# A change to a kernel

A Trainium2 kernel in raw Bass. Each change is traced through the code before it is run; then its result is given, and at the end why.

## The kernel

This version passes the check below. Lines that stand in the diff are not repeated here, as marked.

~~~python
from contextlib import ExitStack
import concourse.bass as bass
from concourse import mybir
F32 = mybir.dt.float32
I32 = mybir.dt.int32
U32 = mybir.dt.uint32
ALU = mybir.AluOpType
ACT = mybir.ActivationFunctionType
AX = mybir.AxisListType
# ... lines 10 to 16 stand in the diff
def din_attention(nc, ids, mask, target, emb, w1a, b1a, w2a, b2a, w1p, b1p, w2p, b2p, out):
    B, T = ids.shape
# ... lines 19 to 27 stand in the diff
        def psum(name, shape):
            return ctx.enter_context(nc.psum_tensor(name, shape, F32))
        def sem(name):
            return ctx.enter_context(nc.semaphore(name))
        raw_ids = sb("raw_ids", [P, G, T], I32)
        keys = sb("keys", [P, G, T])
        raw_target = sb("raw_target", [P, G], I32)
# ... lines 35 to 55 stand in the diff
        ident = sb("ident", [P, P])
        w_feat = sb("w_feat", [P, H])
        w_diff = sb("w_diff", [D, H])
        w_target = sb("w_target", [D, H])
        wp_feat = sb("wp_feat", [P, H])
        wp_diff = sb("wp_diff", [D, H])
        wp_target = sb("wp_target", [D, H])
        w2a_row = sb("w2a_row", [P, H])
        w2p_sb = sb("w2p_sb", [H, 1])
        b1a_row = sb("b1a_row", [P, H])
        b1p_sb = sb("b1p_sb", [H, 1])
        b2a_sb = sb("b2a_sb", [P, 1])
        b2p_sb = sb("b2p_sb", [1, 1])
        t_rows = sb("t_rows", [P, G, D])
        t_cols = sb("t_cols", [D, G, P])
        c_row = sb("c_row", [P, G, H])
        idx = sb("idx", [P, BLOCK], U32)
        hist = sb("hist", [P, RING, CHUNK + 1, 2, D])
        neg_score = sb("neg_score", [P, RING, CHUNK + 1])
        prob = sb("prob", [P, RING, CHUNK + 1])
        count = sb("count", [P, RING, CHUNK + 1])
        prob_sum = sb("prob_sum", [P, CHUNK + 1])
        weighted = sb("weighted", [P, CHUNK + 1, D])
        feat = sb("feat", [P, 2, HALF, P])
        hidden = sb("hidden", [P, 2, HALF, H])
        relu_w2 = sb("relu_w2", [P, CHUNK, H])
        neg_dot = sb("neg_dot", [P, RING, CHUNK])
        denom = sb("denom", [P, 1])
        inv = sb("inv", [P, 1])
        user = sb("user", [P, 2, D])
        user_feat = sb("user_feat", [P, P])
        user_relu = sb("user_relu", [H, P])
        logits = sb("logits", [1, B])
        ps_h = psum("ps_h", [P, 2, HALF, P])
        ps_hidden = psum("ps_hidden", [P, 2, HALF, H])
# ... lines 91 to 101 stand in the diff
        target_idx_ready, targets_gathered = sem("target_idx_ready"), sem("targets_gathered")
        weights_folded, targets_transposed = sem("weights_folded"), sem("targets_transposed")
        t_cols_ready, c_row_product = sem("t_cols_ready"), sem("c_row_product")
        c_row_ready, constants_ready, state_loaded = sem("c_row_ready"), sem("constants_ready"), sem("state_loaded")
        waited = sem("waited")
        idx_staged = sem("idx_staged")
        gathered = [sem(f"gathered{s}") for s in range(RING)]
        product_ready = sem("product_ready")
        h_transposed, feat_ready, hidden_product = sem("h_transposed"), sem("feat_ready"), sem("hidden_product")
        hidden_ready, dots_ready, w2a_negated = sem("hidden_ready"), sem("dots_ready"), sem("w2a_negated")
        neg_score_ready, max_ready, probs_ready = sem("neg_score_ready"), sem("max_ready"), sem("probs_ready")
        weighted_ready, sums_ready, denom_ready = sem("weighted_ready"), sem("sums_ready"), sem("denom_ready")
        user_ready, user_transposed, user_feat_ready = sem("user_ready"), sem("user_transposed"), sem("user_feat_ready")
        pred_product, pred_relu_ready, logit_product = sem("pred_product"), sem("pred_relu_ready"), sem("logit_product")
# ... lines 116 to 128 stand in the diff
                sp.dma_start(target_w[:, :], w1[D:2 * D, :]).then_inc(weights_in, 16)
                sp.dma_start(diff_w[:, :], w1[2 * D:3 * D, :]).then_inc(weights_in, 16)
                sp.dma_start(feat_w[D:2 * D, :], w1[3 * D:4 * D, :]).then_inc(weights_in, 16)
            sp.dma_start(w2a_row[:, :], w2a.rearrange("h a -> a h").broadcast_to([P, H])).then_inc(weights_in, 16)
            sp.dma_start(w2p_sb[:, :], w2p).then_inc(weights_in, 16)
            sp.dma_start(b1a_row[:, :], b1a.rearrange("(a h) -> a h", a=1).broadcast_to([P, H])
                         ).then_inc(weights_in, 16)
            sp.dma_start(b1p_sb[:, :], b1p.rearrange("(h a) -> h a", a=1)).then_inc(weights_in, 16)
# ... lines 137 to 145 stand in the diff
        def _(pool):
            nc.gpsimd.memset(ones[:, :], 1.0).then_inc(ident_ready, 1)
            nc.gpsimd.memset(ident[:, :], 0.0).then_inc(zeroed, 1)
            pool.wait_ge(zeroed, 1)
            nc.gpsimd.affine_select(out=ident[:, :], in_=ident[:, :], compare_op=ALU.not_equal, fill=1.0,
                                    base=0, pattern=[[-1, P]], channel_multiplier=1).then_inc(ident_ready, 1)
            pool.wait_ge(target_idx_ready, 1)
            for g in range(G):
                pool.indirect_dma_start(t_rows[:, g, :], None, emb,
                                        bass.IndirectOffsetOnAxis(target_idx[:, g:g + 1], 0)
                                        ).then_inc(targets_gathered, 16)
            def gathers(k):
                for s in range(RING):
                    pool.wait_ge(idx_staged, k * RING + (s + 1))
                    pool.sem_inc(waited)
                    for j in range(CHUNK):
                        col = s * CHUNK + j
# ... lines 163 to 175 stand in the diff
            pe.wait_ge(targets_gathered, 16 * G)
            for g in range(G):
                last = nc.tensor.transpose(ps_misc[0:D, g * P:(g + 1) * P], t_rows[:, g, :], ident[:, :])
            last.then_inc(targets_transposed, 1)
            pe.wait_ge(weights_folded, 4)
            pe.wait_ge(t_cols_ready, 1)
            for g in range(G):
                last = nc.tensor.matmul(ps_pred[:, g * H:(g + 1) * H], t_cols[:, g, :], w_target[:, :],
# ... lines 184 to 193 stand in the diff
                for s in range(RING):
                    pe.wait_ge(gathered[s], (k + 1) * (16 * CHUNK))
                    pe.wait_ge(product_ready, k * RING + (s + 1))
                    for half in range(2):
                        q = 2 * s + half
                        if q >= 2:
                            pe.wait_ge(feat_ready, first + (q - 1))
                        for j in range(HALF):
                            last = nc.tensor.transpose(
                                ps_h[:, half, j, :],
                                hist[:, s, half * HALF + j, :, :].rearrange("p a d -> p (a d)"), ident[:, :])
                        last.then_inc(h_transposed, 1)
                    for half in range(2):
                        q = 2 * s + half
                        pe.wait_ge(feat_ready, first + (q + 1))
                        if q >= 2:
                            pe.wait_ge(hidden_ready, first + (q - 1))
                        for j in range(HALF):
                            last = nc.tensor.matmul(ps_hidden[:, half, j, :], feat[:, half, j, :], w_feat[:, :],
                                                    start=True, stop=True)
                        last.then_inc(hidden_product, 1)
                pe.wait_ge(user_ready, (k + 1) * 2)
                nc.tensor.transpose(ps_misc[:, 0:P], user[:, :, :].rearrange("p a d -> p (a d)"), ident[:, :]
                                    ).then_inc(user_transposed, 1)
                nc.tensor.matmul(ps_pred[:, 0:P], wp_target[:, :],
                                 t_cols[:, bass.ds(g, 1), :].rearrange("d a p -> d (a p)"), start=True, stop=False)
                pe.wait_ge(user_feat_ready, k + 1)
                nc.tensor.matmul(ps_pred[:, 0:P], wp_feat[:, :], user_feat[:, :],
                                 start=False, stop=True).then_inc(pred_product, 1)
# ... lines 223 to 238 stand in the diff
                    act.wait_ge(max_ready, k * RING + (s + 1))
                    nc.scalar.activation(prob[:, s, :], neg_score[:, s, :], ACT.Exp, scale=-1.0,
                                         bias=neg_score[:, (s + 1) % RING, CHUNK:CHUNK + 1]
                                         ).then_inc(probs_ready, 1)
                def features(q):
                    act.wait_ge(h_transposed, first + (q + 1))
                    if q >= 2:
                        act.wait_ge(hidden_product, first + (q - 1))
                    nc.scalar.copy(feat[:, q % 2, :, :], ps_h[:, q % 2, :, :]).then_inc(feat_ready, 1)
                features(0)
# ... lines 249 to 271 stand in the diff
            nc.vector.tensor_scalar(wrap_target[:, :], raw_target[:, :], 0, V, ALU.is_lt, ALU.mult
                                    ).then_inc(target_clamp, 1)
            dve.wait_ge(target_clamp, 1)
            nc.vector.tensor_tensor(wrap_target[:, :], wrap_target[:, :], raw_target[:, :], ALU.add
                                    ).then_inc(target_clamp, 1)
            dve.wait_ge(target_clamp, 2)
            nc.vector.tensor_scalar(target_idx[:, :], wrap_target[:, :], 0, V - 1, ALU.max, ALU.min
                                    ).then_inc(target_idx_ready, 1)
            flat_keys = keys[:, :, :].rearrange("p g t -> p (g t)")
            flat_ids = raw_ids[:, :, :].rearrange("p g t -> p (g t)")
            flat_mask = mask_u8[:, :, :].rearrange("p g t -> p (g t)")
            def make_keys(lo, hi, before):
                part = slice(lo * T, hi * T)
                nc.vector.tensor_scalar(flat_keys[:, part], flat_ids[:, part], 0, -V, ALU.is_lt, ALU.mult
                                        ).then_inc(keys_step, 1)
                dve.wait_ge(keys_step, before + 1)
                nc.vector.scalar_tensor_tensor(out=flat_keys[:, part], in0=flat_ids[:, part], scalar=-1.0,
                                               in1=flat_keys[:, part], op0=ALU.mult, op1=ALU.add
                                               ).then_inc(keys_step, 1)
                dve.wait_ge(keys_step, before + 2)
                nc.vector.tensor_scalar(flat_keys[:, part], flat_keys[:, part], 0, -(V - 1), ALU.min, ALU.max
                                        ).then_inc(keys_step, 1)
                dve.wait_ge(keys_step, before + 3)
                nc.vector.scalar_tensor_tensor(out=flat_keys[:, part], in0=flat_keys[:, part], scalar=float(V),
# ... lines 296 to 358 stand in the diff
                                        ).then_inc(weights_folded, 1)
                nc.vector.tensor_tensor(target_w[:, :], target_w[:, :], diff_w[:, :], ALU.subtract
                                        ).then_inc(weights_folded, 1)
            nc.vector.tensor_scalar(w2a_row[:, :], w2a_row[:, :], -1.0, None, ALU.mult).then_inc(w2a_negated, 1)
# ... lines 363 to 387 stand in the diff
                                      ).then_inc(state_loaded, 1)
                nc.vector.tensor_copy(neg_score[:, 0, CHUNK:CHUNK + 1], saved_neg_max[:, bass.ds(g, 1)]
                                      ).then_inc(state_loaded, 1)
                def products(s):
                    dve.wait_ge(gathered[s], (k + 1) * (16 * CHUNK))
                    nc.vector.tensor_tensor(hist[:, s, 0:CHUNK, 1, :], hist[:, s, 0:CHUNK, 0, :],
                                            t_rows[:, bass.ds(g, 1), :].broadcast_to([P, CHUNK, D]),
                                            ALU.mult).then_inc(product_ready, 1)
                def half_scores(q):
                    half, slot = q % 2, q * HALF % CHUNK
                    dve.wait_ge(hidden_product, first + (q + 1))
                    nc.vector.tensor_tensor(hidden[:, half, :, :], ps_hidden[:, half, :, :],
                                            c_row[:, bass.ds(g, 1), :].broadcast_to([P, HALF, H]), ALU.add
                                            ).then_inc(hidden_ready, 1)
                    dve.wait_ge(hidden_ready, first + (q + 1))
                    for j in range(HALF):
                        last = nc.vector.scalar_tensor_tensor(
                            out=relu_w2[:, slot + j, :], in0=hidden[:, half, j, :], scalar=0.0,
                            in1=w2a_row[:, :], op0=ALU.max, op1=ALU.mult,
                            accum_out=neg_dot[:, q // 2, slot + j:slot + j + 1])
                    last.then_inc(dots_ready, 1)
                def maximum(s):
# ... lines 410 to 418 stand in the diff
                def running_sums(s):
                    dve.wait_ge(probs_ready, chunks + (s + 1))
                    nc.vector.tensor_tensor(prob[:, s, 0:CHUNK], prob[:, s, 0:CHUNK],
                                            multiplicity[:, bass.ds(k * BLOCK + s * CHUNK, CHUNK)], ALU.mult
                                            ).then_inc(prob_counted, 1)
                    dve.wait_ge(prob_counted, chunks + (s + 1))
                    nc.vector.tensor_tensor(weighted[:, :, :], hist[:, s, :, 0, :],
                                            prob[:, s, :].unsqueeze(2).broadcast_to([P, CHUNK + 1, D]), ALU.mult
                                            ).then_inc(weighted_ready, 1)
                    nc.vector.tensor_tensor_reduce(
                        out=prob_sum[:, :], in0=prob[:, s, :], in1=count[:, s, :], scale=1.0, scalar=0.0,
                        op0=ALU.mult, op1=ALU.add,
                        accum_out=count[:, (s + 1) % RING, CHUNK:CHUNK + 1]).then_inc(sums_ready, 1)
                    dve.wait_ge(weighted_ready, chunks + (s + 1))
# ... lines 433 to 450 stand in the diff
                nc.vector.reciprocal(inv[:, :], denom[:, :]).then_inc(denom_ready, 1)
                dve.wait_ge(denom_ready, k * 2 + 2)
                nc.vector.tensor_scalar(user[:, 0, :], hist[:, 0, CHUNK, 0, :], inv[:, 0:1], None, ALU.mult
                                        ).then_inc(user_ready, 1)
                dve.wait_ge(user_ready, k * 2 + 1)
                nc.vector.tensor_tensor(user[:, 1, :], user[:, 0, :],
                                        t_rows[:, bass.ds(g, 1), :].rearrange("p a d -> p (a d)"), ALU.mult
                                        ).then_inc(user_ready, 1)
                nc.vector.tensor_copy(saved_sum[:, bass.ds(g, 1), :].rearrange("p a d -> p (a d)"),
                                      hist[:, 0, CHUNK, 0, :]).then_inc(state_saved, 1)
                nc.vector.tensor_copy(saved_count[:, bass.ds(g, 1)], count[:, 0, CHUNK:CHUNK + 1]
# ... lines 462 to 486 stand in the diff
    from concourse import mybir as mb
    from concourse.bass_utils import run_bass_kernel_spmd
    nc = bacc.Bacc("TRN2", target_bir_lowering=False, num_devices=1)
    order = ["r_history_ids", "r_history_mask", "r_target_ids", "L0_rec_emb", "L0_rec_W1a", "L0_rec_b1a",
             "L0_rec_W2a", "L0_rec_b2a", "L0_rec_W1p", "L0_rec_b1p", "L0_rec_W2p", "L0_rec_b2p"]
    arrays, args = {}, []
    for name in order:
        a = np.ascontiguousarray(inputs[name])
        if name == "r_target_ids":
            a = np.ascontiguousarray(a.reshape(-1, P).T)
        arrays[name] = a
        args.append(nc.dram_tensor(name, a.shape, mb.dt.from_np(a.dtype), kind="ExternalInput").ap())
    out = nc.dram_tensor("logits_out", (inputs["r_target_ids"].shape[0],), mb.dt.float32,
                         kind="ExternalOutput").ap()
    din_attention(nc, *args, out)
    r = run_bass_kernel_spmd(nc, [arrays], core_ids=[0])
    return r.results[0]["logits_out"]
~~~

## The check

Each version is built for the chip and then run in the instruction-level simulator with its race detector on. The run must end, and the outputs must be finite and agree with the reference within bounds. A version can fail by a data race, a semaphore race, a deadlock, NaN or inf, wrong values, a read of memory that it has not written, or a refusal by the build. The simulator fills memory that was never written with NaN and refuses most reads of bytes that still belong to an earlier tile.

## Change 1, to the kernel above

~~~diff
--- before.py
+++ after.py
@@ -10,7 +10,7 @@
 P = 128
 CHUNK = 8
 HALF = 4
-RING = 5
+RING = 4
 BLOCK = RING * CHUNK
 NEG_MASK = -3e38
 NEG_START = -1e37
@@ -19,9 +19,9 @@
     V, D = emb.shape
     H = w1a.shape[1]
     G = B // P
-    N = T // BLOCK
+    N = -(-T // BLOCK)
     K = G * N
-    assert B == G * P and T == N * BLOCK and 2 * D == P and H == P
+    assert B == G * P and 2 * D == P and H == P and T % 2 == 0 and RING % 2 == 0
     with ExitStack() as ctx:
         def sb(name, shape, dt=F32):
             return ctx.enter_context(nc.sbuf_tensor(name, shape, dt))
@@ -35,21 +35,19 @@
         wrap_target = sb("wrap_target", [P, G])
         target_idx = sb("target_idx", [P, G], U32)
         mask_u8 = sb("mask_u8", [P, G, T], mybir.dt.uint8)
-        left = sb("left", [P, T])
-        is_last = sb("is_last", [P, T])
-        top = sb("top", [P, CHUNK])
-        top_is_last = sb("top_is_last", [P, CHUNK])
-        copies_left = sb("copies_left", [P, 1])
-        copies_top = sb("copies_top", [P, 1])
-        neg_key = sb("neg_key", [P, CHUNK])
-        list_key = sb("list_key", [P, K * BLOCK])
-        list_more = sb("list_more", [P, K * RING])
-        row_idx = sb("row_idx", [P, (K + 1) * BLOCK], U32)
-        multiplicity = sb("multiplicity", [P, K * BLOCK])
-        neg_bias = sb("neg_bias", [P, K * BLOCK])
+        left = sb("left", [P, 2, T])
+        top = sb("top", [P, 2, CHUNK])
+        half_less_last = sb("half_less_last", [P, 2])
+        signs = sb("signs", [P, 2, T])
+        table_size = sb("table_size", [P, CHUNK])
+        list_key = sb("list_key", [P, (K + 1) * BLOCK])
+        sign_sum = sb("sign_sum", [P, (K + 1) * RING])
+        copies = sb("copies", [P, RING])
+        multiplicity = sb("multiplicity", [P, (K + 1) * BLOCK])
+        neg_bias = sb("neg_bias", [P, (K + 1) * BLOCK])
         most_left = sb("most_left", [P, 1])
         ones = sb("ones", [P, 1])
-        more_left = sb("more_left", [1, 1], I32)
+        more_left = sb("more_left", [1, N + 1], I32)
         saved_sum = sb("saved_sum", [P, G, D])
         saved_count = sb("saved_count", [P, G])
         saved_neg_max = sb("saved_neg_max", [P, G])
@@ -91,11 +89,12 @@
         ps_misc = psum("ps_misc", [P, 512])
         ps_pred = psum("ps_pred", [P, 512])
         keys_step, keys_copied = sem("keys_step"), sem("keys_copied")
-        top_ready, removed, round_parts = sem("top_ready"), sem("removed"), sem("round_parts")
-        listed, lists_step, keys_kept = sem("listed"), sem("lists_step"), sem("keys_kept")
+        top_ready, last_ready, removed = sem("top_ready"), sem("last_ready"), sem("removed")
+        counted, lists_step, keys_kept = sem("counted"), sem("lists_step"), sem("keys_kept")
         left_max, left_sum, more_left_ready = sem("left_max"), sem("left_sum"), sem("more_left_ready")
-        rest_staged, prob_counted, state_saved = sem("rest_staged"), sem("prob_counted"), sem("state_saved")
-        ids_in, target_in, mask_in = sem("ids_in"), sem("target_in"), sem("mask_in")
+        prob_counted, state_saved = sem("prob_counted"), sem("state_saved")
+        target_in = sem("target_in")
+        ids_in, mask_in = [sem("ids_in0"), sem("ids_in1")], [sem("mask_in0"), sem("mask_in1")]
         weights_in, out_stored = sem("weights_in"), sem("out_stored")
         zeroed, ident_ready = sem("zeroed"), sem("ident_ready")
         target_clamp = sem("target_clamp")
@@ -116,13 +115,25 @@
         logits_ready = sem("logits_ready")
         WEIGHT_LOADS = 14
         block = ctx.enter_context(nc.Block())
-        def needs_rest(engine):
-            return engine.value_load(more_left[0:1, 0:1], min_val=0, max_val=1) != 0
+        def needed(engine, level):
+            return engine.value_load(more_left[0:1, bass.ds(level, 1)], min_val=0, max_val=1) != 0
+        def further_levels(engine, compute):
+            engine.wait_ge(more_left_ready, 1)
+            with engine.If(needed(engine, 1)):
+                with engine.Fori(1, N) as i:
+                    with engine.If(needed(engine, i)):
+                        compute(i)
+                        engine.wait_ge(more_left_ready, i + 1)
+                        engine.sem_inc(waited)
         @block.sync
         def _(sp):
             sp.dma_start(raw_target[:, :], target).then_inc(target_in, 16)
-            sp.dma_start(raw_ids[:, :, :], ids.rearrange("(g p) t -> p g t", p=P)).then_inc(ids_in, 16)
-            sp.dma_start(mask_u8[:, :, :], mask.rearrange("(g p) t -> p g t", p=P)).then_inc(mask_in, 16)
+            for n, (lo, hi) in enumerate(((0, 1), (1, G))):
+                rows = slice(lo * P, hi * P)
+                sp.dma_start(raw_ids[:, lo:hi, :], ids[rows, :].rearrange("(g p) t -> p g t", p=P)
+                             ).then_inc(ids_in[n], 16)
+                sp.dma_start(mask_u8[:, lo:hi, :], mask[rows, :].rearrange("(g p) t -> p g t", p=P)
+                             ).then_inc(mask_in[n], 16)
             for w1, feat_w, diff_w, target_w in ((w1a, w_feat, w_diff, w_target),
                                                  (w1p, wp_feat, wp_diff, wp_target)):
                 sp.dma_start(feat_w[0:D, :], w1[0:D, :]).then_inc(weights_in, 16)
@@ -137,9 +148,7 @@
             sp.dma_start(b2a_sb[:, :], b2a.rearrange("(h a) -> h a", a=1).broadcast_to([P, 1])).then_inc(weights_in, 16)
             sp.dma_start(b2p_sb[:, :], b2p.rearrange("(h a) -> h a", a=1)).then_inc(weights_in, 16)
             sp.wait_ge(logits_ready, G)
-            sp.wait_ge(more_left_ready, 1)
-            with sp.If(needs_rest(sp)):
-                sp.wait_ge(logits_ready, K)
+            further_levels(sp, lambda i: sp.wait_ge(logits_ready, (i + 1) * G))
             sp.dma_start(out.rearrange("(a b) -> a b", a=1), logits[:, :]).then_inc(out_stored, 16)
             sp.wait_ge(out_stored, 16)
         @block.gpsimd
@@ -163,13 +172,11 @@
                         pool.indirect_dma_start(hist[:, s, j, 0, :], None, emb,
                                                 bass.IndirectOffsetOnAxis(idx[:, col:col + 1], 0)
                                                 ).then_inc(gathered[s], 16)
-            with pool.Fori(0, G) as k:
-                gathers(k)
-            pool.wait_ge(more_left_ready, 1)
-            with pool.If(needs_rest(pool)):
-                pool.wait_ge(rest_staged, 1)
-                with pool.Fori(G, K) as k:
-                    gathers(k)
+            def level(i):
+                with pool.Fori(0, G) as g:
+                    gathers(i * G + g)
+            level(0)
+            further_levels(pool, level)
         @block.tensor
         def _(pe):
             pe.wait_ge(ident_ready, 2)
@@ -184,10 +191,6 @@
                                         start=True, stop=True)
             last.then_inc(c_row_product, 1)
             pe.wait_ge(t_cols_ready, 1)
-            pe.wait_ge(left_max, 1)
-            nc.tensor.matmul(ps_misc[0:1, 0:1], most_left[:, :], ones[:, :], start=True, stop=True
-                             ).then_inc(left_sum, 1)
-            pe.wait_ge(more_left_ready, 1)
             pe.wait_ge(c_row_ready, 1)
             def chunks_of(k, g):
                 first = k * (2 * RING)
@@ -223,16 +226,26 @@
                 pe.wait_ge(pred_relu_ready, k + 1)
                 nc.tensor.matmul(ps_misc[0:1, P:2 * P], w2p_sb[:, :], user_relu[:, :],
                                  start=True, stop=True).then_inc(logit_product, 1)
-            def rest():
-                with pe.Fori(1, N) as i:
-                    with pe.Fori(0, G) as g:
-                        chunks_of(i * G + g, g)
-            with pe.Fori(0, G) as g:
-                chunks_of(g, g)
-            with pe.If(needs_rest(pe)):
-                rest()
+            def level(i):
+                with pe.Fori(0, G - 1) as g:
+                    chunks_of(i * G + g, g)
+                pe.wait_ge(left_max, i + 1)
+                nc.tensor.matmul(ps_misc[0:1, 0:1], most_left[:, :], ones[:, :], start=True, stop=True
+                                 ).then_inc(left_sum, 1)
+                pe.wait_ge(more_left_ready, i + 1)
+                chunks_of(i * G + (G - 1), G - 1)
+            level(0)
+            further_levels(pe, level)
         @block.scalar
         def _(act):
+            def list_entries(k, s):
+                r, half = k * RING + s, s % 2
+                act.wait_ge(top_ready, r + 1)
+                nc.scalar.copy(list_key[:, bass.ds(k * BLOCK + s * CHUNK, CHUNK)], top[:, half, :]
+                               ).then_inc(counted, 1)
+                act.wait_ge(last_ready, r + 1)
+                nc.scalar.activation(signs[:, half, :], left[:, half, :], ACT.Sign, bias=half_less_last[:, half:half + 1],
+                                     accum_out=sign_sum[:, bass.ds(k * RING + s, 1)]).then_inc(counted, 1)
             def chunks_of(k, g):
                 first = k * (2 * RING)
                 def probs(s):
@@ -249,23 +262,25 @@
                 for s in range(RING):
                     features(2 * s + 1)
                     if s + 1 < RING:
+                        list_entries(k + 1, s)
                         features(2 * s + 2)
                     probs(s)
                 act.wait_ge(user_transposed, k + 1)
                 nc.scalar.copy(user_feat[:, :], ps_misc[:, 0:P]).then_inc(user_feat_ready, 1)
+                list_entries(k + 1, RING - 1)
                 act.wait_ge(pred_product, k + 1)
                 nc.scalar.activation(user_relu[:, :], ps_pred[:, 0:P], ACT.Relu,
                                      bias=b1p_sb[:, 0:1]).then_inc(pred_relu_ready, 1)
                 act.wait_ge(logit_product, k + 1)
                 nc.scalar.activation(logits[0:1, bass.ds(g * P, P)], ps_misc[0:1, P:2 * P], ACT.Identity,
                                      bias=b2p_sb[0:1, 0:1]).then_inc(logits_ready, 1)
-            with act.Fori(0, G) as g:
-                chunks_of(g, g)
-            act.wait_ge(more_left_ready, 1)
-            with act.If(needs_rest(act)):
-                with act.Fori(1, N) as i:
-                    with act.Fori(0, G) as g:
-                        chunks_of(i * G + g, g)
+            def level(i):
+                with act.Fori(0, G) as g:
+                    chunks_of(i * G + g, g)
+            for s in range(RING):
+                list_entries(0, s)
+            level(0)
+            further_levels(act, level)
         @block.vector
         def _(dve):
             dve.wait_ge(target_in, 16)
@@ -296,63 +311,54 @@
                                                in1=flat_mask[:, part], op0=ALU.add, op1=ALU.mult
                                                ).then_inc(keys_step, 1)
                 dve.wait_ge(keys_step, before + 4)
-            def one_round(r, chunk):
-                nc.vector.max(top[:, :], left[:, :]).then_inc(top_ready, 1)
+            def list_round(k, s):
+                r, half, other = k * RING + s, s % 2, (s + 1) % 2
+                nc.vector.max(top[:, half, :], left[:, half, :]).then_inc(top_ready, 1)
                 dve.wait_ge(top_ready, r + 1)
-                last = top[:, CHUNK - 1:CHUNK]
-                nc.vector.tensor_scalar(is_last[:, :], left[:, :], last, None, ALU.is_equal, ALU.add,
-                                        accum_out=copies_left[:, :]).then_inc(round_parts, 1)
-                nc.vector.scalar_tensor_tensor(out=left[:, :], in0=left[:, :], scalar=last, in1=left[:, :],
-                                               op0=ALU.is_lt, op1=ALU.mult).then_inc(removed, 1)
-                nc.vector.tensor_scalar(top_is_last[:, :], top[:, :], last, None, ALU.is_equal, ALU.add,
-                                        accum_out=copies_top[:, :]).then_inc(round_parts, 1)
-                nc.vector.tensor_scalar(neg_key[:, :], top[:, :], 1.0, -1.0, ALU.max, ALU.mult
-                                        ).then_inc(round_parts, 1)
-                nc.vector.tensor_copy(list_key[:, bass.ds(chunk * CHUNK, CHUNK)], top[:, :]).then_inc(listed, 1)
-                dve.wait_ge(round_parts, (r + 1) * 3)
-                nc.vector.tensor_scalar(row_idx[:, bass.ds(chunk * CHUNK, CHUNK)], neg_key[:, :], float(V), None,
-                                        ALU.add).then_inc(listed, 1)
-                nc.vector.tensor_tensor(list_more[:, bass.ds(chunk, 1)], copies_left[:, :], copies_top[:, :],
-                                        ALU.subtract).then_inc(listed, 1)
-                dve.wait_ge(listed, (r + 1) * 3)
+                last = top[:, half, CHUNK - 1:CHUNK]
+                nc.vector.tensor_scalar(half_less_last[:, half:half + 1], last, -1.0, 0.5, ALU.mult, ALU.add
+                                        ).then_inc(last_ready, 1)
+                if not (isinstance(k, int) and r == 0):
+                    dve.wait_ge(counted, r * 2)
+                nc.vector.scalar_tensor_tensor(out=left[:, other, :], in0=left[:, half, :], scalar=last,
+                                               in1=left[:, half, :], op0=ALU.is_lt, op1=ALU.mult
+                                               ).then_inc(removed, 1)
                 dve.wait_ge(removed, r + 1)
                 dve.sem_inc(waited)
-            def finish_lists(lo, hi, before):
-                cols, heads = slice(lo * BLOCK, hi * BLOCK), slice(lo * RING, hi * RING)
-                by_chunk = multiplicity[:, cols].rearrange("p (c j) -> p c j", j=CHUNK)
-                nc.vector.tensor_scalar(multiplicity[:, cols], list_key[:, cols], 0.0, None, ALU.is_gt
+            def stage(s):
+                nc.vector.scalar_tensor_tensor(out=idx[:, s * CHUNK:(s + 1) * CHUNK], in0=top[:, s % 2, :],
+                                               scalar=1.0, in1=table_size[:, :], op0=ALU.max, op1=ALU.subtract,
+                                               reverse1=True).then_inc(idx_staged, 1)
+            def finish_lists(k):
+                dve.wait_ge(counted, (k + 1) * (2 * RING))
+                keys_of = list_key[:, bass.ds(k * BLOCK, BLOCK)]
+                nc.vector.tensor_scalar(multiplicity[:, bass.ds(k * BLOCK, BLOCK)], keys_of, 0.0, None, ALU.is_gt
                                         ).then_inc(lists_step, 1)
-                nc.vector.tensor_scalar(neg_bias[:, cols], list_key[:, cols], 0.0, -NEG_MASK,
+                nc.vector.tensor_scalar(neg_bias[:, bass.ds(k * BLOCK, BLOCK)], keys_of, 0.0, -NEG_MASK,
                                         ALU.is_equal, ALU.mult).then_inc(lists_step, 1)
-                dve.wait_ge(lists_step, before + 2)
-                nc.vector.scalar_tensor_tensor(out=by_chunk[:, :, CHUNK - 1], in0=list_more[:, heads], scalar=1.0,
-                                               in1=by_chunk[:, :, CHUNK - 1], op0=ALU.add, op1=ALU.mult
-                                               ).then_inc(lists_step, 1)
-                nc.vector.tensor_scalar(neg_bias[:, cols], neg_bias[:, cols], b2a_sb[:, 0:1], None, ALU.subtract
-                                        ).then_inc(lists_step, 1)
-                dve.wait_ge(lists_step, before + 4)
-            dve.wait_ge(ids_in, 16)
-            dve.wait_ge(mask_in, 16)
+                nc.vector.tensor_scalar(copies[:, :], sign_sum[:, bass.ds(k * RING, RING)], 0.5,
+                                        T / 2 - (CHUNK - 1), ALU.mult, ALU.add).then_inc(lists_step, 1)
+                dve.wait_ge(lists_step, k * 4 + 3)
+                lasts = multiplicity[:, bass.ds(k * BLOCK, BLOCK)].rearrange(
+                    "p (c j) -> p c j", j=CHUNK)[:, :, CHUNK - 1]
+                nc.vector.tensor_tensor(lasts, lasts, copies[:, :], ALU.mult).then_inc(lists_step, 1)
+                dve.wait_ge(lists_step, (k + 1) * 4)
+                dve.sem_inc(waited)
+            nc.vector.memset(table_size[:, :], float(V)).then_inc(constants_ready, 1)
+            dve.wait_ge(constants_ready, 1)
+            dve.wait_ge(ids_in[0], 16)
+            dve.wait_ge(mask_in[0], 16)
             make_keys(0, 1, 0)
-            nc.vector.tensor_copy(left[:, :], keys[:, 0, :]).then_inc(keys_copied, 1)
+            nc.vector.tensor_copy(left[:, 0, :], keys[:, 0, :]).then_inc(keys_copied, 1)
             dve.wait_ge(keys_copied, 1)
             for s in range(RING):
-                one_round(s, s)
-                nc.vector.tensor_copy(idx[:, s * CHUNK:(s + 1) * CHUNK], row_idx[:, s * CHUNK:(s + 1) * CHUNK]
-                                      ).then_inc(idx_staged, 1)
-            nc.vector.tensor_copy(keys[:, 0, :], left[:, :]).then_inc(keys_kept, 1)
+                list_round(0, s)
+                stage(s)
+            nc.vector.tensor_copy(keys[:, 0, :], left[:, 0, :]).then_inc(keys_kept, 1)
+            dve.wait_ge(ids_in[1], 16)
+            dve.wait_ge(mask_in[1], 16)
             make_keys(1, G, 4)
-            with dve.Fori(1, G) as g:
-                nc.vector.tensor_copy(left[:, :], keys[:, bass.ds(g, 1), :].rearrange("p a t -> p (a t)")
-                                      ).then_inc(keys_copied, 1)
-                dve.wait_ge(keys_copied, g + 1)
-                dve.sem_inc(waited)
-                for s in range(RING):
-                    one_round(g * RING + s, g * RING + s)
-                nc.vector.tensor_copy(keys[:, bass.ds(g, 1), :].rearrange("p a t -> p (a t)"), left[:, :]
-                                      ).then_inc(keys_kept, 1)
-                dve.wait_ge(keys_kept, g + 1)
-            nc.vector.tensor_reduce(most_left[:, :], flat_keys, AX.X, ALU.max).then_inc(left_max, 1)
+            finish_lists(0)
             dve.wait_ge(weights_in, 16 * WEIGHT_LOADS)
             for feat_w, diff_w, target_w in ((w_feat, w_diff, w_target), (wp_feat, wp_diff, wp_target)):
                 nc.vector.tensor_tensor(feat_w[0:D, :], feat_w[0:D, :], diff_w[:, :], ALU.add
@@ -363,25 +369,22 @@
             dve.wait_ge(targets_transposed, 1)
             nc.vector.tensor_copy(t_cols[:, :, :].rearrange("d g p -> d (g p)"), ps_misc[0:D, :]
                                   ).then_inc(t_cols_ready, 1)
-            finish_lists(0, G, 0)
             nc.vector.memset(count[:, :, :], 1.0).then_inc(constants_ready, 1)
             nc.vector.memset(saved_sum[:, :, :], 0.0).then_inc(constants_ready, 1)
             nc.vector.memset(saved_count[:, :], 0.0).then_inc(constants_ready, 1)
             nc.vector.memset(saved_neg_max[:, :], -NEG_START).then_inc(constants_ready, 1)
-            nc.vector.memset(row_idx[:, G * BLOCK:(G + 1) * BLOCK], 0).then_inc(constants_ready, 1)
-            nc.vector.memset(row_idx[:, K * BLOCK:], 0).then_inc(constants_ready, 1)
+            nc.vector.memset(more_left[:, :], 0).then_inc(constants_ready, 1)
             dve.wait_ge(constants_ready, 6)
             dve.wait_ge(c_row_product, 1)
             nc.vector.tensor_tensor(c_row[:, :, :], ps_pred[:, :].rearrange("p (g h) -> p g h", g=G),
                                     b1a_row[:, :].unsqueeze(1).broadcast_to([P, G, H]), ALU.add
                                     ).then_inc(c_row_ready, 1)
-            dve.wait_ge(left_sum, 1)
-            nc.vector.tensor_scalar(more_left[:, :], ps_misc[0:1, 0:1], 0.0, None, ALU.is_gt
-                                    ).then_inc(more_left_ready, 1)
             dve.wait_ge(c_row_ready, 1)
             dve.wait_ge(w2a_negated, 1)
-            def chunks_of(k, g):
+            def chunks_of(k, g, next_group):
                 first, chunks = k * (2 * RING), k * RING
+                nc.vector.tensor_copy(left[:, 0, :], keys[:, bass.ds(next_group, 1), :].rearrange("p a t -> p (a t)")
+                                      ).then_inc(keys_copied, 1)
                 nc.vector.tensor_copy(hist[:, 0, CHUNK, 0, :], saved_sum[:, bass.ds(g, 1), :].rearrange(
                     "p a d -> p (a d)")).then_inc(state_loaded, 1)
                 nc.vector.tensor_copy(count[:, 0, CHUNK:CHUNK + 1], saved_count[:, bass.ds(g, 1)]
@@ -410,9 +413,10 @@
                     if s == 0:
                         dve.wait_ge(state_loaded, (k + 1) * 3)
                     dve.wait_ge(dots_ready, first + (2 * s + 2))
-                    nc.vector.tensor_tensor(neg_score[:, s, 0:CHUNK], neg_dot[:, s, :],
-                                            neg_bias[:, bass.ds(k * BLOCK + s * CHUNK, CHUNK)], ALU.add
-                                            ).then_inc(neg_score_ready, 1)
+                    nc.vector.scalar_tensor_tensor(
+                        out=neg_score[:, s, 0:CHUNK], in0=neg_dot[:, s, :], scalar=b2a_sb[:, 0:1],
+                        in1=neg_bias[:, bass.ds(k * BLOCK + s * CHUNK, CHUNK)], op0=ALU.subtract, op1=ALU.add
+                        ).then_inc(neg_score_ready, 1)
                     dve.wait_ge(neg_score_ready, chunks + (s + 1))
                     nc.vector.tensor_reduce(neg_score[:, (s + 1) % RING, CHUNK:CHUNK + 1], neg_score[:, s, :],
                                             AX.X, ALU.min).then_inc(max_ready, 1)
@@ -433,18 +437,20 @@
                     nc.vector.tensor_reduce(hist[:, (s + 1) % RING, CHUNK, 0, :],
                                             weighted[:, :, :].rearrange("p j d -> p d j"),
                                             AX.X, ALU.add).then_inc(sums_ready, 1)
-                    nc.vector.tensor_copy(idx[:, s * CHUNK:(s + 1) * CHUNK],
-                                          row_idx[:, bass.ds((k + 1) * BLOCK + s * CHUNK, CHUNK)]
-                                          ).then_inc(idx_staged, 1)
                     dve.wait_ge(sums_ready, (chunks + (s + 1)) * 2)
                 products(0)
+                dve.wait_ge(keys_copied, k + 2)
+                dve.sem_inc(waited)
                 for s in range(RING):
                     half_scores(2 * s)
                     if s + 1 < RING:
+                        list_round(k + 1, s)
                         products(s + 1)
                     half_scores(2 * s + 1)
                     maximum(s)
                     running_sums(s)
+                    if s + 1 < RING:
+                        stage(s)
                 nc.vector.tensor_scalar(denom[:, :], count[:, 0, CHUNK:CHUNK + 1], 1e-8, None, ALU.max
                                         ).then_inc(denom_ready, 1)
                 dve.wait_ge(denom_ready, k * 2 + 1)
@@ -462,25 +468,25 @@
                                       ).then_inc(state_saved, 1)
                 nc.vector.tensor_copy(saved_neg_max[:, bass.ds(g, 1)], neg_score[:, 0, CHUNK:CHUNK + 1]
                                       ).then_inc(state_saved, 1)
+                list_round(k + 1, RING - 1)
+                stage(RING - 1)
+                nc.vector.tensor_copy(keys[:, bass.ds(next_group, 1), :].rearrange("p a t -> p (a t)"), left[:, 0, :]
+                                      ).then_inc(keys_kept, 1)
+                finish_lists(k + 1)
                 dve.wait_ge(state_saved, (k + 1) * 3)
-            with dve.Fori(0, G) as g:
-                chunks_of(g, g)
-            dve.wait_ge(more_left_ready, 1)
-            with dve.If(needs_rest(dve)):
-                with dve.Fori(0, G) as g:
-                    nc.vector.tensor_copy(left[:, :], keys[:, bass.ds(g, 1), :].rearrange("p a t -> p (a t)")
-                                          ).then_inc(keys_copied, 1)
-                    dve.wait_ge(keys_copied, g + (G + 1))
-                    dve.sem_inc(waited)
-                    with dve.Fori(1, N) as i:
-                        done = G * RING + g * ((N - 1) * RING) + (i - 1) * RING
-                        for s in range(RING):
-                            one_round(done + s, (i * G + g) * RING + s)
-                finish_lists(G, K, 4)
-                nc.vector.tensor_copy(idx[:, :], row_idx[:, G * BLOCK:(G + 1) * BLOCK]).then_inc(rest_staged, 1)
-                with dve.Fori(1, N) as i:
-                    with dve.Fori(0, G) as g:
-                        chunks_of(i * G + g, g)
+                dve.sem_inc(waited)
+                dve.wait_ge(keys_kept, k + 2)
+                dve.sem_inc(waited)
+            def level(i):
+                with dve.Fori(0, G - 1) as g:
+                    chunks_of(i * G + g, g, g + 1)
+                nc.vector.tensor_reduce(most_left[:, :], flat_keys, AX.X, ALU.max).then_inc(left_max, 1)
+                dve.wait_ge(left_sum, i + 1)
+                nc.vector.tensor_scalar(more_left[0:1, bass.ds(i + 1, 1)], ps_misc[0:1, 0:1], 0.0, None, ALU.is_gt
+                                        ).then_inc(more_left_ready, 1)
+                chunks_of(i * G + (G - 1), G - 1, 0)
+            level(0)
+            further_levels(dve, level)
 def kernel(**inputs):
     import numpy as np
     import concourse.bacc as bacc
~~~

### Trace

1. Hunks in order.
- Constants: RING 5 to 4, BLOCK 32, N = ceil(T/32), T and RING even.
- Buffers: `left`, `top`, `half_less_last`, `signs` have two halves. `list_key`, `sign_sum`, `multiplicity` and `neg_bias` span K+1 chunks. `more_left` is [1, N+1].
- Semaphores: `last_ready` and `counted` are new, and `ids_in`/`mask_in` are split. `further_levels` replaces `needs_rest`.
- SP: two loads each for ids and mask, and a wait on `logits_ready` per level.
- Pool: `level(i)`.
- PE: the `most_left` matmul into `ps_misc[0:1, 0:1]` moves between chunks G-2 and G-1 of each level.
- ACT: `list_entries` (copy and Sign with accumulator).
- DVE: `list_round`, `stage`, `finish_lists`, interleaved with scoring of the previous chunk.
- Score: b2a moves into `maximum`.

2. Shapes. `t_cols` (G*P columns) is copied from 512 columns of `ps_misc`, so G = 4. K = 4N. The largest list index is k+1 = K, which fits K+1 blocks. `more_left[i+1]` reaches N, in bounds of N+1.

3. Is the count right? Sign of `left + 0.5 - last` is +1 for integer keys >= last and -1 below. With C such keys the sum is 2C-T, and `0.5*sum + T/2 - 7` is C-7. With g keys strictly above and c copies of last, the top 8 hold 8-g copies, so the last entry stands for c-(8-g)+1 = C-7. They agree. For last = 0, `is_gt` makes the multiplicity 0. Every integer and half-integer here is exact in fp32.

4. Index: `max(top, 1)`, then a reversed subtract from `table_size` = V, gives V - key in 0..V-1. `table_size` is waited with `constants_ready` 1. The six increments (table_size, count, saved_sum, saved_count, saved_neg_max, more_left) match `wait_ge(constants_ready, 6)`.

5. `left` halves. Round r reads half s%2 and writes the other after `counted >= 2r`. Round 0 needs no wait, since half 1 was never read. Round 1 writes half 0 after counted 2, meaning ACT's Sign of round 0 is done. Round 4 (k+1 = 1, s = 0) writes half 1 after counted 8, covering round 3's Sign. The chunk-head copy into half 0 must follow ACT's Sign of s = 2; round s = 3 had waited counted 2r, which covers it.

6. `top`: round r overwrites the entry of r-2, whose ACT copy is covered by round r-1's `counted >= 2(r-1)`. `half_less_last` closes the same way. `stage(s)` reads `top[:, s % 2]` after the `top_ready` wait, and round s+1's `top_ready` wait covers that read before round s+2 overwrites it.

7. Same-engine reads after writes: `removed >= r+1` precedes the next max. `keys_copied >= k+2` matches 1 in the prologue plus one per chunk. `keys_kept >= k+2` likewise ends each chunk, so `tensor_reduce` of `flat_keys` sees finished keys. `lists_step` goes 3 then 4 per k, matching `k * 4 + 3` and `(k + 1) * 4`.

8. Could ACT and DVE lock? DVE in slot s: half_scores(2s) needs features(2s); list_round(k+1, s) needs entries s-1, which ACT does before features(2s). ACT's entries s need this round's `last_ready`, issued before DVE's wait. Features(2s+2) needs products(s+1), issued after list_round. At the end ACT needs `user_transposed`, fed by `user_ready` before list_round(k+1, 3). That round needs counted 2((k+1)4+3), entries 0..2. `finish_lists(k+1)` then needs entry 3. No cycle. Prologue: ACT runs four entries first, so counted reaches 8.

9. Is idx reused safely? products(s) waits `gathered[s]` at (k+1)*128, so Pool has consumed slot s before stage(s) rewrites it. The weighted read of `hist[:, s]` finished under `weighted_ready`. PE's transposes of that slot precede `hidden_product`, on which half_scores(2s+1) waited. The restaging moved later, which only tightens this. `idx_staged` grows 4 per chunk, as the pool waits expect.

10. Levels. In level i, chunks 0..G-2 list groups 1..G-1; the last lists group 0 of level i+1. At the reduce, every group is listed through level i, so `more_left[i+1]` is the right flag. Each engine waits `more_left_ready >= i+1` before loading entry i+1. A skipped level leaves later entries at the memset 0. The extra lists for k+1 run on ACT and DVE equally.

11. Is the moved matmul safe in `ps_misc`? PE waits only `left_max`. Its bytes [0:1, 0:1] were last read by ACT's `user_feat` copy, closed by `user_feat_ready`. ACT's last logits read is of `ps_misc[0:1, P:2 * P]`, disjoint bytes but the same bank and quadrant. The Trainium skill's PSUM page says ACT reading and PE writing one bank × quadrant together collide. DVE's last wait on ACT is `counted`, whose final increment precedes the `wait_ge(pred_product, ...)` on ACT. So no semaphore orders that logits read before the matmul, nor before DVE's read for `more_left`.

12. How close do they come? After entry 3, ACT has one 128-column Relu, PE one matmul, ACT one 128-column Identity. DVE has four list operations in two waited stages, the `keys_kept` wait and a reduce over G*T elements at one per cycle, then PE starts. The Relu, matmul, Identity chain is about three short instructions. T is not printed; for T of a few hundred the reduce alone is near a microsecond, so actual overlap is unlikely, though unguarded. Bytes never overlap.

13. Other operands. `more_left` memset precedes the first flag write by `constants_ready` 6. PE's `ones` is covered by `ident_ready` 2. DVE's read of `ps_misc` follows `left_sum` and PE resumes after `more_left_ready`. GpSimd touches no PSUM. Score: `neg_dot - b2a + neg_bias` equals the old sum up to rounding. The SP waits of 4(i+1) match `logits_ready`. `saved_*` and ring slot 0 close since (3+1)%4 = 0.

14. Weighing. Values, counts, buffer lifetimes and progress all close. The one open point is the bank-level gap of step 11. It involves disjoint bytes and instructions that the likely timing separates; it would show only as a bank conflict. The riskiest new byte-level access is the write of `left[:, other, :]` beside ACT's Sign, closed by `dve.wait_ge(counted, r * 2)`. A pass is forecast, with a data race by bank as the main alternative.

Verdict before the run: it passes the check (chance of passing: 62 in 100).

### Result

The version failed with a data race.

~~~text
PsumBankConflict: PSUM bank conflict (core 0): PE WRITE(ps_misc) and the earlier Activation READ(ps_misc) both use PSUM bank 4, partitions 0-31, and nothing orders them: the earlier instruction is Activation instruction #77 and engine PE is only synchronized with Activation instructions through #76.
Prior Instruction I-1176 : ACT Activation out=[dt.float32@logits_set:R[Activation_tmp_1174][[512, 1], [1, 128]]] in=[dt.float32@ps_misc_set+128:[[512, 1], [1, 128]], dt.float32@b2p_sb_set:[[1, 1], [1, 1]], 1, 0] func=ActivationFunctionType.Identity  update:S[logits_ready]++1
Current Instruction I-588 :  PE Matmult wait:S[left_max]>=1 out=[dt.float32@ps_misc_set:[[512, 1], [1, 1]]] in=[dt.float32@ones_set:[[1, 128], [1, 1]], dt.float32@most_left_set:[[1, 128], [1, 1]]] start_tensor_calc=True stop_tensor_calc=True tile_size=(128, 32) tile_position=(0, 0)  update:S[left_sum]++1
~~~

## Trying a fix

Step 11 found it: Activation instruction #77, I-1176, is the Identity read at `ps_misc_set+128` that raises `logits_ready`. PE's I-588, the `most_left` matmul, waits only on `left_max` and is synchronized through #76. Both use bank 4, partitions 0-31. PE must wait for that read.

~~~diff
--- before.py
+++ after.py
@@ -230,4 +230,5 @@
                 with pe.Fori(0, G - 1) as g:
                     chunks_of(i * G + g, g)
+                pe.wait_ge(logits_ready, i * G + (G - 1))
                 pe.wait_ge(left_max, i + 1)
                 nc.tensor.matmul(ps_misc[0:1, 0:1], most_left[:, :], ones[:, :], start=True, stop=True
~~~

Before the matmul of level i, ACT has raised `logits_ready` once for each of i * G + (G - 1) chunks, so the wait covers the last Identity read. DVE's flag read inherits that order through `left_sum`. ACT's remaining work there needs only the `logit_product` that PE already issued and DVE's list round, so no cycle forms. ACT's later increments follow the counted ones. A second fault hidden by the first is the main risk, and a modest one. Chance of passing: 86 in 100.

The patched version passed the check.

The patch cures the fault: the passing run confirms that one PE wait orders the logits read before the matmul, though the patched version was not run on a chip. It gives up the possible overlap of those two and keeps the whole change. The forecast's "and DVE's list round" is false: at the new wait PE has passed `pred_relu_ready`, and ACT issues that Relu after `list_entries(k + 1, RING - 1)`.

## Why change 1 failed

The deciding rule is in the Trainium skill's PSUM page: two engines on one bank and quadrant at once collide, whatever the columns. Before the change the matmul ran ahead of the first chunk, so no logits read existed. Inside chunks, the next `user` transpose is protected by PE's waits for `feat_ready` increments that ACT issues after the logits read. Overlap on a chip would mean error 1004 and possibly wrong logits.

The trace in hindsight. The forecast was wrong, though step 11 reached the fault: "So no semaphore orders that logits read before the matmul". Steps 12 and 14 then discounted it. Step 12 called overlap "unlikely, though unguarded" from estimated durations with T unprinted, and step 14 leaned on "instructions that the likely timing separates". The race detector asks whether anything orders the pair, and estimated durations order nothing.

The printed code showed this before the run: PE stands at `pe.wait_ge(left_max, i + 1)`, while ACT's increment of `logits_ready` is awaited only by SP.

Step 11 was also incomplete: it traced DVE's route to ACT but omitted PE's direct `pred_relu_ready` wait. That wait covers the Relu and stops one instruction short, so its conclusion stands. The patched version keeps the six `constants_ready` increments of step 4 and the two `counted` increments per round that step 5 relies on, and it passed.

To carry over. When a PSUM access is added or moved, list every other engine's last access before it and first access after it in that bank and quadrant, reads included and at any column, and require a semaphore chain between each one and the moved access. An unordered pair found this way decides the forecast, and an estimate of durations does not close it.
